# A change to a kernel

A Trainium2 kernel in raw Bass. Each change is traced through the code before it is run; then its result is given, and at the end why.

## The inputs

From the reference program:

~~~python
kernel_name = 'mk_decoder_postln_d2_seqx_r4_3348e7'
~~~

The reference program's inputs, by name, type and shape:

~~~text
x: float32 [1, 2048, 256]
ctx_1024: float32 [1, 1601, 256]
mask_BxS2_bf1: bool [1, 1601]
L0_attn_w_qkv: float32 [768, 256]
L0_attn_b_qkv: float32 [768]
L0_attn_w_out: float32 [256, 256]
L0_attn_b_out: float32 [256]
L0_xattn_wq_w: float32 [256, 256]
L0_xattn_wq_b: float32 [256]
L0_xattn_wk_w: float32 [256, 256]
L0_xattn_wk_b: float32 [256]
L0_xattn_wv_w: float32 [256, 256]
L0_xattn_wv_b: float32 [256]
L0_xattn_wo_w: float32 [256, 256]
L0_xattn_wo_b: float32 [256]
L0_ffn_norm_scale: float32 [256]
L0_ffn_gate_w: float32 [256, 8]
L0_ffn_gate_b: float32 [8]
L0_ffn_mlp1_w: float32 [8, 256, 1024]
L0_ffn_mlp1_b: float32 [8, 1024]
L0_ffn_mlp2_w: float32 [8, 512, 256]
L0_ffn_mlp2_b: float32 [8, 256]
L1_attn_Wq: float32 [256, 256]
L1_attn_bq: float32 [256]
L1_attn_Wk: float32 [256, 256]
L1_attn_bk: float32 [256]
L1_attn_Wv: float32 [256, 256]
L1_attn_bv: float32 [256]
L1_attn_Wo: float32 [256, 256]
L1_attn_bo: float32 [256]
L1_xattn_ln_gamma: float32 [256]
L1_xattn_ln_beta: float32 [256]
L1_xattn_w_q: float32 [256, 1024]
L1_xattn_w_kv: float32 [256, 2048]
L1_xattn_w_out: float32 [1024, 256]
L1_xattn_b_out: float32 [256]
L1_xattn_gate: float32 [1]
L1_ffn_weight: float8_e4m3fn [256, 256]
L1_ffn_weight_scale: float32 []
L1_ffn_bias: float32 [256]
~~~

## The kernel

This version passes the check below. Parts that the changes do not touch are left out, as marked.

~~~python
from contextlib import ExitStack
import concourse.bass as bass
from concourse import mybir
ALU = mybir.AluOpType
ACT = mybir.ActivationFunctionType
AX = mybir.AxisListType
F32 = mybir.dt.float32
BF16 = mybir.dt.bfloat16
I32 = mybir.dt.int32
U32 = mybir.dt.uint32
U8 = mybir.dt.uint8
RMAX = bass.bass_isa.ReduceOp.max
# ... lines 13 to 17 left out
QT = S // P
CH = 512
QC = S // CH
H = 16
DH = D // H
# ... lines 23 to 101 left out
def project(nc, G, A, tag, srcT, nk, wq, wk, wv, bq, bk, bv, rope, mask, V):
    kt = tiles_of(nk)
    NQK = 2 * KC
    with ExitStack() as stack:
# ... lines 106 to 201 left out
        def _(act):
# ... lines 203 to 232 left out
                nc.scalar.activation(parts[:, u % 2, 0, 0:n], full[:, u % 2, 0:n], ACT.Copy).then_inc(split, 1)
                act.wait_ge(rest_done, 2 * u + 1)
                nc.scalar.activation(parts[:, u % 2, 1, 0:n], rest[:, 0:n], ACT.Copy).then_inc(split, 1)
                act.wait_ge(rest_done, 2 * u + 2)
                nc.scalar.activation(parts[:, u % 2, 2, 0:n], rest[:, 0:n], ACT.Copy).then_inc(split, 1)
            act.wait_ge(v_clear, 4)
            for t, (a, m) in enumerate(kt):
                act.wait_ge(v_formed, t + 1)
                nc.scalar.activation(V[0:m, t, :, 0:DH],
                                     vbanks[t % 2][0:m, 0:D].rearrange("p (h d) -> p h d", h=H),
                                     ACT.Copy).then_inc(v_taken, 1)
        @block.vector
        def _(dve):
            if rope:
                dve.wait_ge(loaded, n_loads * 16)
            for u, (w, oc) in enumerate(units):
                n = S if w == 0 else nk
                if rope:
                    scale = 0.25 if w == 0 else 1.0
                    for c, (a, m) in enumerate(chunks[u]):
                        at = (ends[u - 1] if u else 0) + c
                        dve.wait_ge(formed, at + 1)
                        if at:
                            dve.wait_ge(roped, at)
                        nc.vector.scalar_tensor_tensor(out=part[:, 0, 0:m], in0=banks[(2 * at) % 4][:, 0:m],
                                                       scalar=scale, in1=cos[:, a:a + m], op0=ALU.mult,
                                                       op1=ALU.mult).then_inc(r_chain, 1)
                        nc.vector.scalar_tensor_tensor(out=part[:, 1, 0:m], in0=banks[(2 * at + 1) % 4][:, 0:m],
                                                       scalar=scale, in1=sin[:, a:a + m], op0=ALU.mult,
                                                       op1=ALU.mult).then_inc(taken, 1)
                        dve.wait_ge(r_chain, at + 1)
                        dve.wait_ge(taken, at + 1)
                        nc.vector.tensor_tensor(full[:, u % 2, a:a + m], part[:, 0, 0:m], part[:, 1, 0:m],
                                                ALU.add).then_inc(roped, 1)
                dve.wait_ge(split, 3 * u + 1)
                if rope:
                    dve.wait_ge(roped, ends[u])
                nc.vector.tensor_tensor(rest[:, 0:n], full[:, u % 2, 0:n], parts[:, u % 2, 0, 0:n],
                                        ALU.subtract).then_inc(rest_done, 1)
                dve.wait_ge(split, 3 * u + 2)
                nc.vector.tensor_tensor(rest[:, 0:n], rest[:, 0:n], parts[:, u % 2, 1, 0:n],
                                        ALU.subtract).then_inc(rest_done, 1)
            dve.wait_ge(v_clear, 4)
            if mask is not None:
                dve.wait_ge(loaded, n_loads * 16)
                nc.vector.tensor_scalar(maskf[:, 0:nk], maskb[:, 0:nk], 1.0, -NEG, ALU.subtract,
                                        ALU.mult).then_inc(masked, 1)
                dve.wait_ge(masked, 1)
            nc.vector.tensor_copy(G.mask_row[:], maskf[:]).then_inc(masked, 1)
def load_head(nc, G, eng, h, nk, Kb, Qm, Qt, sem):
    slot = h & (SLOTS - 1)
    count = 0
    for j, (qp, kp) in enumerate(SPLITS):
        rows = slice(j * DH, (j + 1) * DH)
        eng.dma_start(Kb[rows, bass.ds(slot * S, nk)], G.k_parts[kp, bass.ds(h * DH, DH), 0:nk]).then_inc(sem, 16)
        count += 1
        for Q in (Qm, Qt):
            if Q is not None:
                eng.dma_start(Q[rows, bass.ds(slot * S, S)], G.q_parts[qp, bass.ds(h * DH, DH), :]).then_inc(sem, 16)
                count += 1
    return count
def attend_top(nc, G, tag, nk, V):
    kt = tiles_of(nk)
    NKT = len(kt)
    key_chunks = tiles_of(nk, CH)
    NSEG = 64
    seg_w = nk // NSEG
    segs = [(j * seg_w, seg_w if j < NSEG - 1 else nk - j * seg_w) for j in range(NSEG)]
    DEEP = 3
# ... lines 302 to 307 stand in the diff
        Qm = s.sb("q_stack_max", [ROWS, SLOTS * S], BF16)
        Qt = s.sb("q_stack_cut", [ROWS, SLOTS * S], BF16)
        score = s.sb("score", [P, 4, nk])
        cand = s.sb("cand", [P, 2, NSEG + 3, 8])
        deeps = [s.sb(f"deep{b}", [P, 9]) for b in range(2)]
        eighths = [s.sb(f"eighth{b}", [P, 1]) for b in range(2)]
        tops = [s.sb(f"top{b}", [P, 8 * ROUNDS]) for b in range(2)]
        top_full = s.sb("top_full", [P, 8 * ROUNDS])
        flag, anyflag = s.sb("flag", [P, 4]), s.sb("anyflag", [P, 4])
        stat = s.sb("stat", [P, 2 * QT])
        stat_head = s.sb("stat_head", [P, 2 * QT])
        statT = s.sb("statT", [2 * QT, P])
        stat_rest = s.sb("stat_rest", [2 * QT, P])
        stat_parts = s.sb("stat_parts", [2 * QT, 3, P], BF16)
        expd = s.sb("expd", [P, 2, CH])
        chosen = s.sb("chosen", [P, 2, CH])
        prob = s.sb("prob", [P, 2, QC, CH])
        Vh = s.sb("v_head", [P, 2, 2 * DH])
        O_out = s.sb("o_out", [P, CH])
        sA = [s.ps(f"by_query{b}", [P, CH]) for b in range(2)]
        yP = [s.ps(f"less_max{b}", [P, CH]) for b in range(2)]
        xP = [s.ps(f"less_cut_ps{b}", [P, CH]) for b in range(2)]
        O = s.ps("o_sum", [P, CH])
        turned = s.ps("turned", [P, CH])
        (ready, loaded, a_formed, a_taken, s_free, y_formed, y_taken, x_formed, x_taken, weighed, staged,
         pv_done, o_formed, o_taken, o_stored, recorded, flagged, reduced, stats_set, st_turned, st_split,
         st_loaded, chose, passed) = (s.sem(x) for x in (
             "ready", "loaded", "a_formed", "a_taken", "s_free", "y_formed", "y_taken", "x_formed",
             "x_taken", "weighed", "staged", "pv_done", "o_formed", "o_taken", "o_stored", "recorded",
             "flagged", "reduced", "stats_set", "st_turned", "st_split", "st_loaded", "chose", "passed"))
        chains = [s.sem("chain0"), s.sem("chain1")]
        full_chain, turn_chain = s.sem("full_chain"), s.sem("turn_chain")
        A_AHEAD, S_AHEAD, Y_AHEAD, X_AHEAD, W_AHEAD, PV_AHEAD, O_AHEAD = 2, 4, 2, 2, 2, 2, 1
        READY = 7
        block = stack.enter_context(nc.Block())
        def hold(eng, *events):
            for sem, n in events:
                eng.wait_ge(sem, n)
# ... lines 346 to 355 stand in the diff
                    search(ha, 0, LAG)
                products(hb, 0, 0)
                with eng.Fori(1, G4) as g:
                    for u in range(4):
# ... lines 360 to 376 stand in the diff
            def load(h):
                load_head(nc, G, sp, h, nk, Kb, Qm, Qt, loaded)
                hold(sp, (loaded, per_head * (h + 1) + SLOTS * 16))
            def stats(h):
                hold(sp, (st_split, h + 1))
                slot = h & (SLOTS - 1)
                for j in range(3):
                    row = slice(SHIFT_ROW + j, SHIFT_ROW + j + 1)
                    sp.dma_start(Qm[row, bass.ds(slot * S, S)], stat_parts[0:QT, j]).then_inc(st_loaded, 16)
                    sp.dma_start(Qt[row, bass.ds(slot * S, S)], stat_parts[QT:2 * QT, j]).then_inc(st_loaded, 16)
                hold(sp, (st_loaded, 96 * (h + 1) + 16))
            sp.sem_inc(st_loaded, 16)
            sp.wait_ge(ready, READY)
            for slot in range(SLOTS):
                sp.dma_start(Kb[MASK_ROW:MASK_ROW + 1, slot * S:(slot + 1) * S], G.mask_row[:]).then_inc(loaded, 16)
            for h in range(4):
                load(h)
                if h >= 2:
                    stats(h - 2)
            with sp.Fori(2, H - 2) as h:
                hold(sp, (o_formed, h - 1))
                load(h + 2)
                stats(h)
            stats(H - 2)
            stats(H - 1)
        @block.gpsimd
        def _(pool):
            nc.gpsimd.memset(Kb[:], 0.0).then_inc(ready, 1)
            pool.wait_ge(ready, 1)
            nc.gpsimd.memset(Kb[MASK_ROW:ROWS, :], 1.0).then_inc(ready, 1)
            pool.wait_ge(ready, 2)
            nc.gpsimd.memset(Qm[MASK_ROW:ROWS, :], 1.0).then_inc(ready, 1)
            pool.wait_ge(ready, 3)
            nc.gpsimd.memset(Qt[MASK_ROW:ROWS, :], 1.0).then_inc(ready, 1)
            pool.wait_ge(ready, 4)
            for b in range(2):
                nc.gpsimd.memset(deeps[b][:, 8:9], -3.0e38).then_inc(ready, 1)
            pool.wait_ge(ready, 6)
            nc.gpsimd.memset(O_out[:], 0.0).then_inc(ready, 1)
            pool.wait_ge(ready, READY)
            pool.sem_inc(weighed, W_AHEAD)
            def reduce(n, u):
# ... lines 419 to 425 stand in the diff
                hold(pool, (pv_done, m - 2 + 1 + PV_AHEAD))
                nc.gpsimd.tensor_copy(Vh[:, b], V[:, bass.ds(j, 1), bass.ds(h, 1), :]).then_inc(staged, 1)
                for c in range(QC):
                    hold(pool, (chose, 4 * m + c + 1), (y_taken, 4 * m + c + 1 + Y_AHEAD))
# ... lines 430 to 436 stand in the diff
                hold(pool, (pv_done, h * NKT + PV_AHEAD))
            heads(pool, search, products, turn, b_start, lambda h: None)
        @block.tensor
        def _(pe):
            pe.wait_ge(ready, READY)
            def search(h, g, u):
                if isinstance(g, int) and g == 0 and u == 0:
                    hold(pe, (loaded, 3 * len(SPLITS) * 16 * (h + 1) + SLOTS * 16))
                n = h * QT + 4 * g + u
                slot = h & (SLOTS - 1)
                for c, (a, w) in enumerate(key_chunks):
                    hold(pe, (a_taken, 4 * n + c - 2 + 1 + A_AHEAD))
                    nc.tensor.matmul(sA[c % 2][:, 0:w],
                                     Qt[0:SHIFT_ROW, bass.ds(slot * S + (4 * g + u) * P, P)],
                                     Kb[0:SHIFT_ROW, bass.ds(slot * S + a, w)],
                                     start=True, stop=True).then_inc(a_formed, 1)
            def by_key(h, j):
                m = h * NKT + j
                slot = h & (SLOTS - 1)
                for c in range(QC):
                    for Q, bank, formed, taken, ahead in ((Qm, yP, y_formed, y_taken, Y_AHEAD),
                                                          (Qt, xP, x_formed, x_taken, X_AHEAD)):
                        hold(pe, (taken, 4 * m + c - 2 + 1 + ahead))
                        nc.tensor.matmul(bank[c % 2][:], Kb[:, bass.ds(slot * S + j * P, P)],
                                         Q[:, bass.ds(slot * S + c * CH, CH)],
                                         start=True, stop=True).then_inc(formed, 1)
            def sums(h, j, b):
                m = h * NKT + j
                hold(pe, (staged, m + 1),
                     (weighed, 4 * (m + 1) + W_AHEAD))
                for c in range(QC):
                    mm = nc.tensor.matmul(O[32 * c:32 * (c + 1), :], Vh[:, b], prob[:, b, c],
                                          start=False, stop=False, skip_group_check=True)
                mm.then_inc(pv_done, 1)
            def products(h, j, b):
                by_key(h, j)
                if not (isinstance(j, int) and j == 0):
                    sums(h, j - 1, 1 - b)
            def turn(h):
                hold(pe, (stats_set, h + 1))
                nc.tensor.transpose(turned[0:2 * QT, 0:P], stat_head[:], G.ident[:]).then_inc(st_turned, 1)
            def b_start(h):
                hold(pe, (o_taken, h + O_AHEAD))
                nc.tensor.matmul(O[:], G.zerob[:, 0:P], G.zerob[:], start=True, stop=False, skip_group_check=True)
                hold(pe, (st_loaded, 96 * (h + 1) + 16))
            def b_end(h):
                sums(h, NKT - 1, (NKT - 1) % 2)
                hold(pe, (pv_done, (h + 1) * NKT + PV_AHEAD))
                pe.sem_inc(o_formed, 1)
            pe.sem_inc(pv_done, PV_AHEAD)
            heads(pe, search, products, turn, b_start, b_end)
        @block.scalar
        def _(act):
            act.sem_inc(a_taken, A_AHEAD)
            act.sem_inc(y_taken, Y_AHEAD)
            act.sem_inc(x_taken, X_AHEAD)
            act.sem_inc(o_taken, O_AHEAD)
            act.sem_inc(o_stored, 16)
            act.wait_ge(ready, READY)
            def search(h, g, u):
                n = h * QT + 4 * g + u
                hold(act, (s_free, n - 4 + 1 + S_AHEAD))
                for c, (a, w) in enumerate(key_chunks):
                    hold(act, (a_formed, 4 * n + c + 1))
                    nc.scalar.activation(score[:, u, a:a + w], sA[c % 2][:, 0:w], ACT.Copy).then_inc(a_taken, 1)
            def products(h, j, b):
                m = h * NKT + j
                for c in range(QC):
                    hold(act, (x_formed, 4 * m + c + 1),
                         (weighed, 4 * m + c - 2 + 1 + W_AHEAD))
                    nc.scalar.activation(chosen[:, c % 2], xP[c % 2][:], ACT.Relu, scale=-STEEP).then_inc(x_taken, 1)
                    hold(act, (y_formed, 4 * m + c + 1))
                    nc.scalar.activation(expd[:, c % 2], yP[c % 2][:], ACT.Exp).then_inc(y_taken, 1)
                    hold(act, (x_taken, 4 * m + c + 1 + X_AHEAD))
                    nc.scalar.activation(chosen[:, c % 2], chosen[:, c % 2], ACT.Exp, scale=-1.0).then_inc(chose, 1)
            def b_end(h):
                hold(act, (o_formed, h + 1),
                     (o_stored, 64 * h + 16))
                nc.scalar.activation(O_out[:], O[:], ACT.Copy).then_inc(o_taken, 1)
                hold(act, (o_taken, h + 1 + O_AHEAD))
                for c in range(QC):
                    act.dma_start(G.sums[bass.ds(h, 1), :, c * CH:(c + 1) * CH],
                                  O_out[32 * c:32 * (c + 1), :]).then_inc(o_stored, 16)
            heads(act, search, products, lambda h: None, lambda h: None, b_end)
            act.wait_ge(o_stored, 64 * H + 16)
        @block.vector
        def _(dve):
            dve.sem_inc(s_free, S_AHEAD)
            dve.wait_ge(ready, READY)
            def largest(values, into, count, at, between=lambda r: None):
                for r in range(2 * ROUNDS - 1):
                    some = into[:, 8 * (r // 2):8 * (r // 2) + 8]
                    between(r)
                    if at + r:
                        dve.wait_ge(count, at + r)
                    if r % 2 == 0:
                        nc.vector.max(some, values).then_inc(count, 1)
                    else:
                        nc.vector.match_replace(values, some, values, -3.0e38).then_inc(count, 1)
                return at + 2 * ROUNDS - 1
            def record(i, source, count):
                nc.vector.tensor_scalar(stat[:, bass.ds(i, 1)], source[:, 0:1], -1.0, None, ALU.mult).then_inc(count, 1)
                nc.vector.tensor_scalar(stat[:, bass.ds(QT + i, 1)], source[:, TOPK - 1:TOPK],
                                        source[:, TOPK:TOPK + 1], -0.5, ALU.add, ALU.mult).then_inc(count, 1)
            def tile(n, u, i1, i2, h_done):
                new, old = cand[:, u % 2], cand[:, (u - 1) % 2]
                count, other = chains[u % 2], chains[(u + 1) % 2]
                deep, eighth, top = (x[(u - 1) % 2] for x in (deeps, eighths, tops))
                steps = 2 * ROUNDS + 1
                def some_segments(r):
                    for j in range(NSEG * r // steps, NSEG * (r + 1) // steps):
                        if n is not None:
                            a, w = segs[j]
                            seg = nc.vector.max(new[:, j], score[:, u, a:a + w])
                            if j == NSEG - 1:
                                seg.then_inc(count, 1)
                if n is not None:
                    hold(dve, (a_taken, 4 * (n + 1) + A_AHEAD))
                if i1 is None:
                    for r in range(steps):
                        some_segments(r)
                    dve.wait_ge(count, 1)
                    dve.sem_inc(passed, 1)
                    return
                nc.vector.max(deep[:, 0:8], old[:, 0:NSEG, DEEP:8]).then_inc(count, 1)
                nc.vector.tensor_reduce(eighth[:], old[:, 0:NSEG, 7], AX.X, ALU.max).then_inc(count, 1)
                some_segments(0)
                if i2 is not None:
                    check(H * QT - 2 if n is None else n - 2, (u - 2) % 4, i2)
                    if h_done is not None:
                        nc.vector.tensor_copy(stat_head[:], stat[:]).then_inc(stats_set, 1)
                dve.wait_ge(count, 2)
                nc.vector.tensor_copy(old[:, NSEG:NSEG + 3, 0:3], deep[:].rearrange("p (a b) -> p a b", a=3)).then_inc(count, 1)
                dve.sem_clear(other)
                at = largest(old[:, :, 0:DEEP], top, count, 3, lambda r: some_segments(r + 1))
                if n is not None:
                    some_segments(steps - 1)
                    at += 1
                if h_done is not None:
                    split_shifts(h_done)
                dve.wait_ge(count, at)
                record(i1, top, recorded)
                nc.vector.tensor_scalar(flag[:, (u - 1) % 4:(u - 1) % 4 + 1], eighth[:], deep[:, 7:8],
                                        top[:, TOPK:TOPK + 1], ALU.max, ALU.is_gt).then_inc(flagged, 1)
            def check(n, u, i):
                hold(dve, (reduced, n + 1))
                found = dve.value_load(anyflag[0:1, u:u + 1].bitcast(I32), min_val=0, max_val=0x3F800000)
                with dve.If(found > 0):
                    dve.sem_clear(full_chain)
                    at = largest(score[:, u], top_full, full_chain, 0)
                    dve.wait_ge(full_chain, at)
                    record(i, top_full, full_chain)
                    dve.wait_ge(full_chain, at + 2)
                dve.sem_inc(s_free, 1)
            def split_shifts(h):
                dve.sem_clear(turn_chain)
                hold(dve, (st_turned, h + 1),
                     (st_loaded, 96 * h + 16))
                nc.vector.tensor_copy(statT[:], turned[0:2 * QT, 0:P]).then_inc(turn_chain, 1)
                dve.wait_ge(turn_chain, 1)
                nc.vector.tensor_copy(stat_parts[:, 0], statT[:]).then_inc(turn_chain, 1)
                dve.wait_ge(turn_chain, 2)
                nc.vector.tensor_tensor(stat_rest[:], statT[:], stat_parts[:, 0], ALU.subtract).then_inc(turn_chain, 1)
                dve.wait_ge(turn_chain, 3)
                nc.vector.tensor_copy(stat_parts[:, 1], stat_rest[:]).then_inc(turn_chain, 1)
                dve.wait_ge(turn_chain, 4)
                nc.vector.tensor_tensor(stat_rest[:], stat_rest[:], stat_parts[:, 1], ALU.subtract).then_inc(turn_chain, 1)
                dve.wait_ge(turn_chain, 5)
                nc.vector.tensor_copy(stat_parts[:, 2], stat_rest[:]).then_inc(st_split, 1)
                hold(dve, (st_split, h + 1))
            def group(h, g, first, prev_head):
                for u in range(4):
                    n = h * QT + 4 * g + u
                    if isinstance(g, int):
                        i1 = (u - 1) % QT if u >= 1 or not first else None
                        i2 = (u - 2) % QT if u >= 2 or not first else None
                    else:
                        i1, i2 = 4 * g + (u - 1), 4 * g + (u - 2)
                    tile(n, u, i1, i2, prev_head if u == 1 else None)
            group(0, 0, True, None)
            with dve.Fori(1, G4) as g:
                group(0, g, False, None)
            with dve.Fori(0, H - 1) as h:
                group(h + 1, 0, False, h)
                with dve.Fori(1, G4) as g:
                    group(h + 1, g, False, None)
            tile(None, 0, QT - 1, QT - 2, None)
            check(H * QT - 1, 3, QT - 1)
            nc.vector.tensor_copy(stat_head[:], stat[:]).then_inc(stats_set, 1)
            split_shifts(H - 1)
def finish(nc, G, A, tag, wo, bo, den_eps):
    with ExitStack() as stack:
        s = Scope(nc, stack, tag)
        w_rows, wT = s.sb("w_rows", [P, KC, D]), s.sb("wT", [P, KC, D])
        bias = s.sb("bias", [1, D])
        num, den = s.sb("num", [P, KC, S]), s.sb("den", [P, KC, S])
        banks = [s.ps(f"bank{b}", [P, CH]) for b in range(4)]
        loaded, turned, w_ready, normed, formed, added = (s.sem(x) for x in (
            "loaded", "turned", "w_ready", "normed", "formed", "added"))
        block = stack.enter_context(nc.Block())
        LOADS = (2 + 2 * H) * 16
        STEPS = KC * (3 if den_eps else 2)
        @block.sync
        def _(sp):
            sp.dma_start(w_rows[:], wo.rearrange("(c p) d -> p c d", p=P)).then_inc(loaded, 16)
            sp.dma_start(bias[:], bo).then_inc(loaded, 16)
            for h in range(H):
                c, r = divmod(h * DH, P)
                sp.dma_start(num[r:r + DH, c], G.sums[h, 0:DH]).then_inc(loaded, 16)
                sp.dma_start(den[r:r + DH, c], G.sums[h, DH:2 * DH]).then_inc(loaded, 16)
        @block.tensor
        def _(pe):
            pe.wait_ge(loaded, LOADS)
            for ic in range(KC):
                for oc in range(KC):
                    mm = nc.tensor.transpose(banks[0][:, ic * D + oc * P:ic * D + (oc + 1) * P],
                                             w_rows[:, oc, ic * P:(ic + 1) * P], G.ident[:])
            mm.then_inc(turned, 1)
            pe.wait_ge(w_ready, 1)
            pe.wait_ge(normed, STEPS)
            for t in range(QT):
                if t >= 4:
                    pe.wait_ge(added, t - 3)
                bank = banks[t % 4][:, 0:D]
                for c in range(KC):
                    nc.tensor.matmul(bank, num[:, c, t * P:(t + 1) * P], wT[:, c], start=(c == 0), stop=False)
                nc.tensor.matmul(bank, G.ones[0:1, 0:P], bias[:], start=False, stop=True).then_inc(formed, 1)
        @block.scalar
        def _(act):
            act.wait_ge(turned, 1)
            nc.scalar.activation(wT[:], banks[0][:].rearrange("p (c d) -> p c d", c=KC), ACT.Copy).then_inc(w_ready, 1)
        @block.vector
        def _(dve):
            dve.wait_ge(loaded, LOADS)
            k = 0
            for c in range(KC):
                if den_eps:
                    nc.vector.tensor_scalar(den[:, c], den[:, c], den_eps, None, ALU.add).then_inc(normed, 1)
                    k += 1
                    dve.wait_ge(normed, k)
                nc.vector.reciprocal(den[:, c], den[:, c]).then_inc(normed, 1)
                k += 1
                dve.wait_ge(normed, k)
                nc.vector.tensor_tensor(num[:, c], num[:, c], den[:, c], ALU.mult).then_inc(normed, 1)
                k += 1
            for t in range(QT):
                dve.wait_ge(formed, t + 1)
                nc.vector.tensor_tensor(G.x_tok[:, t], banks[t % 4][:, 0:D], G.x_tok[:, t], ALU.add).then_inc(added, 1)
    layer_norm(nc, G, A, tag + "n")
def layer_norm(nc, G, A, tag, out=None, affine=None):
    with ExitStack() as stack:
        s = Scope(nc, stack, tag)
        bn = s.sb("bn", [P, QT, 6])
        mv = s.sb("mv", [P, QT, 2])
        dev = s.sb("dev", [P, QT])
        eps = s.sb("eps", [P, 1])
        y_tok = s.sb("y_tok", [P, QT, D]) if affine else G.x_tok
        if affine:
# ... lines 695 to 759 left out
def attend_causal(nc, G, tag, V):
    with ExitStack() as stack:
# ... lines 762 to 776 left out
        (ready, loaded, a_formed, a_taken, y_formed, y_taken, staged, pv_done, o_formed, o_taken,
         o_stored, chain, maxed, stats_set, st_turned, st_split, st_loaded, passed) = (s.sem(x) for x in (
             "ready", "loaded", "a_formed", "a_taken", "y_formed", "y_taken", "staged", "pv_done",
             "o_formed", "o_taken", "o_stored", "chain", "maxed", "stats_set", "st_turned", "st_split",
# ... lines 781 to 785 left out
        def hold(eng, *events):
            for sem, n in events:
                eng.wait_ge(sem, n)
            if eng in (nc.vector, nc.gpsimd, nc.sync):
                eng.sem_inc(passed, 1)
# ... lines 791 to 794 left out
        def heads(eng, step, a_end=None, b_end=None):
            def level(ha, hb, L):
# ... lines 797 to 799 left out
                with eng.Fori(0, 2) as jj:
                    pair(jj)
            def head(ha, hb):
                for L in range(QC):
                    level(ha, hb, L)
                if b_end and hb is not None:
                    b_end(hb)
                if a_end and ha is not None:
                    a_end(ha)
            head(0, None)
            with eng.Fori(0, H - 1) as h:
                head(h + 1, h)
            head(None, H - 1)
        @block.sync
        def _(sp):
# ... lines 815 to 833 left out
            with sp.Fori(2, H - 2) as h:
# ... lines 835 to 837 left out
            stats(H - 2)
            stats(H - 1)
# ... lines 840 to 860 left out
        def _(pe):
# ... lines 862 to 892 left out
            def head(ha, hb):
                if ha is not None:
                    hold(pe, (loaded, 2 * len(SPLITS) * 16 * (ha + 1) + SLOTS * 16))
                if hb is not None:
                    b_start(hb)
                    hold(pe, (st_loaded, 48 * (hb + 1) + 16))
                for i in range(QT):
                    L = i // 4
                    for c in range(QC):
                        if hb is not None and L + c < QC:
                            by_key(hb, i, L + c)
                        if ha is not None and c <= L:
                            by_query(ha, i, c)
                        if hb is not None and i and c == 1:
                            sums(hb, i - 1)
                if hb is not None:
                    b_end(hb)
                if ha is not None:
                    a_end(ha)
# ... lines 912 to 914 left out
            def b_end(h):
                sums(h, QT - 1)
                hold(pe, (pv_done, (h + 1) * QT + PV_AHEAD))
                pe.sem_inc(o_formed, 1)
            def a_end(h):
                hold(pe, (stats_set, h + 1))
                nc.tensor.transpose(turned[0:32, 0:P], stat[:], G.ident[:]).then_inc(st_turned, 1)
            head(0, None)
            with pe.Fori(0, H - 1) as h:
                head(h + 1, h)
            head(None, H - 1)
        @block.scalar
        def _(act):
# ... lines 928 to 939 left out
            def b_end(h):
                hold(act, (o_formed, h + 1),
                     (o_stored, 64 * h + 16))
                nc.scalar.activation(O_out[:], O[:], ACT.Copy).then_inc(o_taken, 1)
                hold(act, (o_taken, h + 1 + O_AHEAD))
                for c in range(QC):
                    act.dma_start(G.sums[bass.ds(h, 1), :, c * CH:(c + 1) * CH],
                                  O_out[32 * c:32 * (c + 1), :]).then_inc(o_stored, 16)
            heads(act, step, b_end=b_end)
            act.wait_ge(o_stored, 64 * H + 16)
        @block.vector
        def _(dve):
# ... lines 952 to 966 left out
            def a_end(h):
                hold(dve, (maxed, (h + 1) * QT + M_AHEAD))
                dve.sem_inc(stats_set, 1)
# ... lines 970 to 1126 left out
def moe_experts(nc, G, A, M):
    HT = HID // P
    with ExitStack() as stack:
# ... lines 1130 to 1144 left out
        def hold(eng, *events):
            for sem, n in events:
                eng.wait_ge(sem, n)
            if eng in (nc.gpsimd, nc.sync):
                eng.sem_inc(passed, 1)
        def pairs(eng, body):
            with eng.Fori(0, EXPERTS // 2) as ep:
                for u in range(2):
                    with eng.Fori(0, QC // 2) as cc:
                        body(ep, u, cc, (ep * 2 + u) * (QC // 2) + cc)
        @block.sync
        def _(sp):
# ... lines 1157 to 1165 left out
            with sp.Fori(1, EXPERTS // 2) as ep:
# ... lines 1167 to 1255 left out
XI = H * XH
# ... lines 1257 to 1349 left out
def attend_wide(nc, G, V):
    kt = tiles_of(NCTX)
    NKT = len(kt)
    key_chunks = tiles_of(NCTX, CH)
    NCH = len(key_chunks)
    with ExitStack() as stack:
        s = Scope(nc, stack, "l1xc")
        k32, q32 = s.sb("k32", [XROWS, XSLOTS * NKT * P]), s.sb("q32", [XROWS, XSLOTS * S])
# ... lines 1358 to 1370 left out
        (ready, a_loaded, b_loaded, a_formed, a_taken, y_formed, y_taken, k_staged, v_staged, pv_done,
         o_formed, o_taken, o_stored, maxed, stats_set, st_turned, st_out, st_loaded, passed) = (s.sem(x) for x in (
             "ready", "a_loaded", "b_loaded", "a_formed", "a_taken", "y_formed", "y_taken", "k_staged",
             "v_staged", "pv_done", "o_formed", "o_taken", "o_stored", "maxed", "stats_set", "st_turned",
# ... lines 1375 to 1379 left out
        def hold(eng, *events):
            for sem, n in events:
                eng.wait_ge(sem, n)
            if eng in (nc.vector, nc.gpsimd, nc.sync):
                eng.sem_inc(passed, 1)
        def heads(eng, step, a_end=None, b_start=None, b_end=None):
# ... lines 1386 to 1388 left out
            start = 1 if eng is nc.tensor else 0
            def head(ha, hb):
                if b_start and hb is not None:
                    b_start(hb)
                if hb is None:
                    with eng.Fori(0, QT // 2) as g:
                        pair(ha, None, g)
                else:
                    if start:
                        pair(ha, hb, 0)
                    with eng.Fori(start, NKT // 2) as g:
                        pair(ha, hb, g)
                    pair(ha, hb, NKT // 2, last=True)
                    if ha is not None:
                        for g in range(NKT // 2 + 1, QT // 2):
                            pair(ha, None, g)
                if b_end and hb is not None:
                    b_end(hb)
                if a_end and ha is not None:
                    a_end(ha)
            head(0, None)
            with eng.Fori(0, H - 1) as h:
                head(h + 1, h)
            head(None, H - 1)
        @block.sync
        def _(sp):
# ... lines 1415 to 1424 left out
            def load_b(h):
                slot = h & (XSLOTS - 1)
                rows = bass.ds(h * XH, XH)
                sp.dma_start(k32[0:XH, bass.ds(slot * NKT * P, NCTX)], G.wide_k[rows, 0:NCTX]).then_inc(b_loaded, 16)
# ... lines 1429 to 1442 left out
            with sp.Fori(1, H - 1) as h:
                hold(sp, (stats_set, h))
# ... lines 1445 to 1448 left out
            stats(H - 1)
        @block.gpsimd
        def _(pool):
            last = NCTX - (NKT - 1) * P
            steps = [(k32[:], 0.0), (k32[X_MASK:XROWS], 1.0), (q32[X_MASK:XROWS], 1.0), (km[:], 0.0),
                     (stat[:], 0.0), (O_out[:], 0.0), (part_max[:], 0.0)]
            for slot in range(XSLOTS):
                at = slot * NKT * P
                steps += [(k32[X_MASK:X_MASK + 1, at:at + NCTX], 0.0),
                          (k32[X_MASK:X_MASK + 1, at + NCTX:at + NKT * P], NEG)]
# ... lines 1459 to 1464 left out
            def step(ha, hb, g, u):
                if hb is not None:
                    i = 2 * g + u
                    m = hb * NKT + i
# ... lines 1469 to 1472 left out
                    nc.gpsimd.tensor_copy(Kh[:, u], k32[:, bass.ds(slot * NKT * P + i * P, P)]).then_inc(k_staged, 1)
# ... lines 1474 to 1476 left out
            def b_start(h):
                hold(pool, (pv_done, h * NKT + AHEAD))
            heads(pool, step, b_start=b_start)
        @block.tensor
        def _(pe):
# ... lines 1482 to 1492 left out
            def by_key(h, g, u, c):
                m = h * NKT + 2 * g + u
# ... lines 1495 to 1509 left out
            def step(ha, hb, g, u):
                if ha is not None and u == 0:
                    hold(pe, (a_loaded, A_LOADS * (ha + 1)))
                if hb is not None:
                    if u == 0:
                        hold(pe, (st_loaded, 16 * (hb + 1) + 16))
                    m = hb * NKT + 2 * g + u
                    hold(pe, (k_staged, m + 1))
                first = isinstance(g, int) and g == 0 and u == 0
# ... lines 1519 to 1530 left out
            def b_end(h):
                for c in range(QC):
                    sums((h + 1) * NKT - 1, (NKT - 1) % 2, c)
                hold(pe, (pv_done, (h + 1) * NKT + AHEAD))
                pe.sem_inc(o_formed, 1)
            def a_end(h):
                hold(pe, (stats_set, h + 1))
                nc.tensor.transpose(turned[0:32, 0:P], stat[:], G.ident[:]).then_inc(st_turned, 1)
            heads(pe, step, a_end=a_end, b_start=b_start, b_end=b_end)
        @block.scalar
        def _(act):
# ... lines 1542 to 1545 left out
            def step(ha, hb, g, u):
                if hb is not None:
                    m = hb * NKT + 2 * g + u
# ... lines 1549 to 1552 left out
            def b_start(h):
                hold(act, (pv_done, h * NKT + AHEAD))
            def b_end(h):
                hold(act, (o_formed, h + 1), (o_stored, 128 * h + 16))
                for b in range(2):
                    nc.scalar.activation(O_out[:, b], O[b][:], ACT.Copy)
                nc.scalar.activation(O_out[:, 2], Den[:], ACT.Copy).then_inc(o_taken, 1)
                hold(act, (o_taken, h + 2))
                for c in range(QC):
                    half = (c % 2) * XH
                    act.dma_start(G.wide_sums[bass.ds(h, 1), 0:XH, c * CH:(c + 1) * CH],
                                  O_out[half:half + XH, c // 2]).then_inc(o_stored, 16)
                    act.dma_start(G.wide_sums[bass.ds(h, 1), XH:XH + 32, c * CH:(c + 1) * CH],
                                  O_out[32 * c:32 * (c + 1), 2]).then_inc(o_stored, 16)
            heads(act, step, b_start=b_start, b_end=b_end)
            act.wait_ge(o_stored, 128 * H + 16)
        @block.vector
        def _(dve):
# ... lines 1571 to 1584 left out
            def a_end(h):
                dve.sem_inc(stats_set, 1)
# ... lines 1587 to 1756 left out
def decoder(nc, A, out, stages=99):
    G = Resident()
    with ExitStack() as stack:
# ... lines 1760 to 1775 left out
        G.wide_sums = nc.dram_tensor("wide_sums", (H, XH + 32, S), F32, kind="Internal").ap()
        G.sums = nc.dram_tensor("sums", (H, 2 * DH, S), F32, kind="Internal").ap()
        load_inputs(nc, G, A)
        with ExitStack() as layer:
            V = Scope(nc, layer, "l0a").sb("v", [P, QT, H, 2 * DH])
# ... lines 1781 to 1786 left out
        if stages > 1:
            with ExitStack() as layer:
                V = Scope(nc, layer, "l0x").sb("v", [P, len(tiles_of(NCTX)), H, 2 * DH])
# ... lines 1790 to 1805 left out
        if stages > 3:
            with ExitStack() as layer:
                V = Scope(nc, layer, "l1a").sb("v", [P, QT, H, 2 * DH])
# ... lines 1809 to 1861 left out
~~~

## The check

Each version is built for the chip and then run in the instruction-level simulator with its race detector on. The run must end, and the outputs must be finite and agree with the reference within bounds. A version can fail by a data race, a semaphore race, a deadlock, NaN or inf, wrong values, a read of memory that it has not written, or a refusal by the build. The simulator fills memory that was never written with NaN and refuses most reads of bytes that still belong to an earlier tile. The race detector takes semaphore waits and drains, with what follows from them, as order. Queue order serves between TensorE's matmuls and transposes, except in the row-tile case below; on another engine it does not order a compute instruction's write after an earlier compute instruction's read, whatever the distance. It also counts as data races, when nothing orders them, two engines on one PSUM bank and 32-partition quadrant, reads included; two matmuls from different row tiles of one tiling mode into one bank and quadrant; and two Pool instructions in which different Q7 cores both read or both write the same 16 partitions, the cores being counted from each operand's start partition. A wait on an engine's compute instruction covers its earlier compute instructions. Most reads of SBUF or PSUM bytes last written under another tensor's name are refused, padding included.

## Change 1, to the kernel above

~~~diff
--- before.py
+++ after.py
@@ -302,6 +302,7 @@
     ROUNDS = TOPK // 8 + 1
     G4 = QT // 4
     LAG = 3
+    TAIL = NKT - (QT - LAG)
     with ExitStack() as stack:
         s = Scope(nc, stack, tag)
         Kb = s.sb("k_stack", [ROWS, SLOTS * S], BF16)
@@ -346,10 +347,14 @@
             if eng in (nc.vector, nc.gpsimd, nc.sync):
                 eng.sem_inc(passed, 1)
         def heads(eng, search, products, turn, b_start, b_end):
-            def head(ha, hb):
+            def head(ha, hb, before):
                 for u in range(LAG):
                     if ha is not None:
                         search(ha, 0, u)
+                    if before is not None and u < TAIL:
+                        products(before, QT - LAG + u, (QT - LAG + u) % 2)
+                if before is not None:
+                    b_end(before)
                 turn(hb)
                 b_start(hb)
                 if ha is not None:
@@ -360,17 +365,25 @@
                         if ha is not None:
                             search(ha, g, u)
                         products(hb, 4 * g + (u - LAG), (u - LAG) % 2)
-                for j in range(QT - LAG, NKT):
-                    products(hb, j, j % 2)
-                b_end(hb)
+                if not TAIL:
+                    b_end(hb)
             for u in range(4):
                 search(0, 0, u)
             with eng.Fori(1, G4) as g:
                 for u in range(4):
                     search(0, g, u)
-            with eng.Fori(0, H - 1) as h:
-                head(h + 1, h)
-            head(None, H - 1)
+            if TAIL:
+                head(1, 0, None)
+                with eng.Fori(1, H - 1) as h:
+                    head(h + 1, h, h - 1)
+                head(None, H - 1, H - 2)
+                for j in range(QT - LAG, NKT):
+                    products(H - 1, j, j % 2)
+                b_end(H - 1)
+            else:
+                with eng.Fori(0, H - 1) as h:
+                    head(h + 1, h, None)
+                head(None, H - 1, None)
         @block.sync
         def _(sp):
             per_head = 3 * len(SPLITS) * 16
@@ -419,7 +432,7 @@
                 hold(pool, (flagged, n + 1))
                 nc.gpsimd.partition_all_reduce(anyflag[:, u:u + 1], flag[:, u:u + 1], P, RMAX).then_inc(reduced, 1)
             def search(h, g, u):
-                if not (isinstance(g, int) and isinstance(h, int)) or u >= 2:
+                if not (isinstance(g, int) and isinstance(h, int) and h == 0) or u >= 2:
                     reduce(h * QT + 4 * g + u - 2, (u - 2) % 4)
             def products(h, j, b):
                 m = h * NKT + j
@@ -430,7 +443,7 @@
                     nc.gpsimd.tensor_tensor(prob[:, b, c], expd[:, c % 2], chosen[:, c % 2],
                                             ALU.mult).then_inc(weighed, 1)
             def turn(h):
-                if isinstance(h, int):
+                if isinstance(h, int) and h == H - 1:
                     reduce(H * QT - 2, 2)
                     reduce(H * QT - 1, 3)
             def b_start(h):
~~~

### Trace

1. The hunks in diff order.
- A new Python constant `TAIL = NKT - (QT - LAG)`.
- `head` takes `before`. Products of an older head (tiles `QT - LAG + u`) are placed between the three first searches of `ha`, then `b_end(before)`, and only after that `turn(hb)` and `b_start(hb)`. This touches expd, chosen, prob, Vh, bank O, O_out, and semaphores weighed, staged, pv_done, o_formed, o_taken.
- The tail loop leaves the head body. `b_end(hb)` stays there only when TAIL is 0. The outer loop is peeled: `head(1, 0, None)`, a Fori over 1..H-2, `head(None, H - 1, H - 2)`, then a last tail.
- Pool `search` now skips its reduce only for a Python-int `h == 0`.
- Pool `turn` reduces only for `h == H - 1`.

2. Sizes. The counts `4 * m + c` with `c in range(QC)` give QC = 4, so S = 2048, QT = 16, G4 = 4. The head body always runs products 0 (u = 3, g = 0) and 1..12 (g = 1..3). So NKT is at least 13, and TAIL is 0 to 3. With nk = S, NKT is 16 and TAIL is 3. The call sites are left out. `attend_top` takes `nk` and `tag` as parameters, and the change keeps one branch for TAIL 0 and one for nonzero TAIL. Layer l1a allocates V with QT tiles, which fits a call with 16 key tiles, while the cross attention has NCTX. Which calls exist is not printed. Traces below take TAIL = 3, then the other values.

3. Pool's conditions. With `head(1, 0, None)`, search gets h = 1 as an int, so the old test would have skipped reduce(14) and reduce(15) at u = 0 and 1. The new test `h == 0` runs them: reduce(16 + 0 - 2) and reduce(15). `turn(0)` with int 0 no longer issues the final reduces; `turn(15)` still issues 254 and 255. Each tile is reduced once and in order, so this pair of hunks is consistent.

4. Do product indices and buffer parities hold? Tail tiles 13, 14, 15 use b = 1, 0, 1, which follows tile 12 with b = 0. `sums(h, j - 1, 1 - b)` keeps its alternation, and m = h*16 + j runs contiguously, since the tail of head h-1 precedes tile 0 of head h. O is cleared by `b_start(hb)` after `b_end(before)`, and it holds `o_taken, h + O_AHEAD`, which ACT raises in b_end(h-1). The order of use of O is preserved.

5. Does SP still get ahead far enough? SP trip h holds `o_formed, h - 1`, then loads head h + 2 and stores stats(h). PE in head(h+1, h, h-1) searches head h+1, loaded on trip h-1, which needed o_formed h-2. That comes from b_end(h-3), two heads earlier. `b_start(h)` needs stats(h), whose trip needs b_end(h-2), done in the previous head. The loading chain has no cycle, and slots are overwritten only after o_formed, as before.

6. Can moving `turn(hb)` behind the tail close a loop through Pool and DVE? Take the first affected trip, head(2, 1, 0).
Pool's order is search(2,0,0), products(0,13), search(2,0,1), products(0,14), search(2,0,2), products(0,15).
- search u = 0 is reduce(30): `hold(pool, (flagged, n + 1))` needs 31. DVE raises flagged once per tile from tile 1 on, so tile n brings it to n, and tile 31 suffices.
- search u = 1 is reduce(31): flagged 32, given by tile 32, the u = 0 tile of group(2, 0). No h_done there, so it proceeds.
- search u = 2 is reduce(32): flagged 33, given by tile 33, the u = 1 tile with `prev_head` = 1.

7. Tile 33 on DVE. It runs check(31), which reduce(31) satisfies, then `nc.vector.tensor_copy(stat_head[:], stat[:]).then_inc(stats_set, 1)`. Later comes `split_shifts(h_done)` with h = 1, holding `(st_turned, h + 1)`, i.e. 2. The flag instruction with `then_inc(flagged, 1)` stands after split_shifts in the code. DVE's own instruction stream is serial and stops at that wait, so flagged stays 32 until PE performs turn(1).

8. PE in head(2, 1, 0): search 0, products(0,13), search 1, products(0,14), search 2, products(0,15), `b_end(before)` with before = 0, then `turn(hb)`. b_end(0) calls sums(0, 15), which holds `(weighed, 4 * (m + 1) + W_AHEAD)` with m = 15, i.e. 64 + 2 = 66. It also holds staged 16. Both come from Pool's products(0, 15). After products(0, 14), weighed is 60 + 2 = 62 and staged is 15. Pool cannot reach products(0, 15), because search(2,0,2) precedes it and waits for flagged 33.

9. So the cycle is: PE waits at sums(0,15) for Pool's tile 15; Pool waits in reduce(32) for flagged 33; DVE waits in split_shifts(1) for st_turned 2; PE issues that transpose only after b_end(0). Could an engine run past its wait? The Trainium skill's overview page gives each engine its own instruction stream and program counter, synchronizing through semaphores; the waits here sit in those streams ahead of the needed instructions. Initial credits do not help: W_AHEAD is already in the 66, and flagged and st_turned have no credit. In the old order turn(1) came directly after the three searches, which need nothing from Pool's products.

10. The other TAIL values. With TAIL 2, products 13 and 14 stand before search u = 2 on Pool, so b_end's needs are met and the cycle opens. TAIL 1 likewise. With TAIL 0 the old order stands. The hang therefore depends on a call with NKT = 16. `attend_wide` runs a half pair at `NKT // 2` over NCTX, which suggests an odd tile count there, and 13 = QT - LAG fits the TAIL 0 branch. The nonzero branch then serves nk = S.

11. Other places. ACT's b_end waits o_formed and never meets it, so it stalls as a consequence. The last head, head(None, 15, 14), has no searches, so Pool would be free there, but it is never reached. No earlier race shows: head(1, 0, None) has no tail, and its turn(0) follows three searches as before.

12. Forecast: a circular wait in head(2, 1, 0) over weighed, flagged and st_turned, independent of timing, for a 16-tile call. The remaining doubt is whether such a call exists among the lines left out. A hang is the expected result.

Verdict before the run: it deadlocks (chance of passing: 9 in 100).

### Result

The version deadlocked.

~~~text
DeadlockException: Deadlock detected!
simulate(): machine quiescent with 7 timeline(s) still parked — deadlock:
  Core 0: PE waits for PL, PL waits for DVE, DVE waits for PE.
  The program has branches, so an instruction said to be still to come may never run.
  Core 0: PE is stuck at I-23679 (FusedRegOps, just before kernel.py:481): l1ac_staged (Sem110) is 15 and must be >= 16. PL I-12753 (TensorCopy, kernel.py:440) adds 1 on each pass of its loop, and PL is stuck in that loop at I-12841; 18 more instructions would add to it.
  Core 0: PL is stuck at I-12841 (EventSemaphore, just before kernel.py:433): l1ac_flagged (Sem116) is 32 and must be >= 33. DVE I-17905 (TensorScalarPtr, kernel.py:592) adds 1 on each pass of its loop, and DVE is stuck in that loop at I-23781; 8 more instructions would add to it.
  Core 0: DVE is stuck at I-23781 (FusedRegOps, just before kernel.py:608): l1ac_st_turned (Sem119) is 1 and must be >= 2. PE I-14259 (Matmult, kernel.py:490) would add 1, but comes 7 instructions after I-23679, where PE is stuck; 1 more instruction would add to it.
  Core 0: SP is stuck at I-12268 (EventSemaphore, just before kernel.py:398): l1ac_st_split (Sem120) is 1 and must be >= 2. DVE I-18090 (TensorCopy, kernel.py:618) adds 1 on each pass of its loop, and DVE is stuck in that loop at I-23781; 1 more instruction would add to it.
  ... the rest is left out
~~~

## Trying a fix

Step 9 found this cycle: PE lacks `staged` 16 at line 481, Pool lacks `flagged` 33 at line 433, and DVE lacks `st_turned` 2 at line 608. The transpose must precede the last tail product, yet follow the third search.

~~~diff
--- before.py
+++ after.py
@@ -352,9 +352,10 @@
                     if ha is not None:
                         search(ha, 0, u)
+                    if u == LAG - 1:
+                        turn(hb)
                     if before is not None and u < TAIL:
                         products(before, QT - LAG + u, (QT - LAG + u) % 2)
                 if before is not None:
                     b_end(before)
-                turn(hb)
                 b_start(hb)
                 if ha is not None:
~~~

PE now issues `turn(1)` before tile 15. Its `stats_set` 2 needs Pool only through `reduce(31)`, which precedes tile 14, so DVE can raise `flagged` to 33 and Pool can reach tile 15. The transpose has its own bank, and `O` keeps its order. Pool's final reduces now stand before the last tail tile of head 14 and need only DVE. A race in the later heads, hidden by the early hang, is the remaining risk. Chance of passing: 88 in 100.

The patched version passed the check.

The run confirms that issuing `turn(hb)` ahead of the last tail tile cures the hang; the patched version was not run on a chip. PE now waits for `stats_set` before that tile. "must precede" and "follow the third search" are too strong: by the printed code, deferring `split_shifts` by a tile would also open the circle, and `stats_set` needs only the second search.

## Why change 1 failed

The code decides the case: where each engine's wait stands, in its own stream, ahead of the instruction that the next engine needs, and no credit is spare, the circle cannot open.

The unchanged kernel finished the tail of head h-1 on PE and Pool before the three searches and ran `turn(hb)` right after them, so PE needed no tail weight in between.

A chip would hang too: the Trainium skill's overview page gives engines separate instruction streams joined only by semaphores.

The trace in hindsight. Steps 6 to 9 decided it, and the message bears them out. A side claim of step 11 is false, "ACT's b_end waits o_formed and never meets it": ACT does not reach `b_end`. In `products(0, 15)` at c = 2 it needs `weighed` 60 + 2 - 2 + 1 + 2 = 63, and `weighed` is 62.

Steps 2 and 10 rested on call sites left out, and 13 tiles for NCTX was a guess that the runs do not settle. The doubt whether a 16-tile call exists is settled by the message for the l1ac scope: `staged` must reach 16 while `st_turned` is still 1, so no product of head 1 has begun and head 0 has a sixteenth tile.

To carry over. When work of an earlier head is moved ahead of a handoff such as `turn`, write out for each engine what its stream must pass before it gives the signal others await, and follow the waits around for the first trip that has the moved work.
